# Pacing the GpSimd queue's indirect DMAs: filler memsets between the late token scatters and between the expert result scatters

A Trainium2 kernel in raw Bass, reviewed for correctness before it was run.

## The reference

~~~python
import numpy as np
import jax
import jax.numpy as jnp
def _softmax(x, axis=-1):
    return jax.nn.softmax(x, axis=axis)
def _gelu(x):
    return jax.nn.gelu(x, approximate=True)
def _silu(x):
    return jax.nn.silu(x)
def _sigmoid(x):
    return jax.nn.sigmoid(x)
def _layernorm(x, axis=-1, eps=1e-05):
    m = jnp.mean(x, axis=axis, keepdims=True)
    v = jnp.var(x, axis=axis, keepdims=True)
    return (x - m) / jnp.sqrt(v + eps)
def _scatter_add(tgt, idx, src, axis=0):
    return tgt.at[idx].add(src)
def _segment_sum(src, seg, n):
    return jax.ops.segment_sum(src, seg, n)
kernel_name = 'mk_audio_tower_d1_tok_audfeat1024_r4_892d62'
def setup_inputs(seed: int=0):
    np.random.seed(seed)
    _w = jnp.asarray
    def _rec_inputs():
        import jax
        import jax.numpy as jnp
        _rk = jax.random.key(seed)
        x = 7.22013e-05 + 1.00017 * jax.random.normal(jax.random.fold_in(_rk, 1), (128, 256, 8), jnp.float32)
        return x
    x = _rec_inputs()
    def _L0_tok_setup():
        import jax, jax.numpy as jnp
        import numpy as np
        B, S, C_IN = (128, 2048, 8)
        PERIOD, N_FILTERS, D_MODEL = (16, 64, 256)
        key = jax.random.key(seed)
        k1, k2, k3, k4 = jax.random.split(key, 4)
        x = jax.random.normal(k1, (B, S, C_IN), dtype=jnp.float32)
        conv_w = jax.random.normal(k2, (C_IN, N_FILTERS, PERIOD), dtype=jnp.float32) * (1.0 / np.sqrt(PERIOD))
        fan_in = N_FILTERS * C_IN
        emb_w = jax.random.normal(k3, (D_MODEL, fan_in), dtype=jnp.float32) * (1.0 / np.sqrt(fan_in))
        emb_b = jax.random.normal(k4, (D_MODEL,), dtype=jnp.float32) * 0.01
        return {'x': x, 'conv_w': conv_w, 'emb_w': emb_w, 'emb_b': emb_b}
    _L0_tok_all = _L0_tok_setup()
    _L0_tok_in = {k: v for k, v in _L0_tok_all.items() if k in ('conv_w', 'emb_w', 'emb_b')}
    del _L0_tok_all
    def _L0_attn_setup():
        import jax, jax.numpy as jnp
        import numpy as np
        DIM = 256
        HEADS = 16
        DIM_HEAD = DIM // HEADS
        LATENT = DIM // 4
        SCALE = DIM_HEAD ** (-0.5)
        key = jax.random.key(seed)
        ks = jax.random.split(key, 8)
        B, S = (2, 512)
        init = lambda k, shape, fan_in: jax.random.normal(k, shape, jnp.float32) * fan_in ** (-0.5)
        return {'x': jax.random.normal(ks[0], (B, S, DIM), jnp.float32), 'Wq': init(ks[1], (DIM, DIM), DIM), 'bq': jnp.zeros((DIM,), jnp.float32), 'Wl': init(ks[2], (DIM, LATENT), DIM), 'bl': jnp.zeros((LATENT,), jnp.float32), 'Wk': init(ks[3], (LATENT, DIM), LATENT), 'bk': jnp.zeros((DIM,), jnp.float32), 'Wv': init(ks[4], (LATENT, DIM), LATENT), 'bv': jnp.zeros((DIM,), jnp.float32), 'Wo': init(ks[5], (DIM, DIM), DIM), 'bo': jnp.zeros((DIM,), jnp.float32)}
    _L0_attn_all = _L0_attn_setup()
    _L0_attn_in = {k: v for k, v in _L0_attn_all.items() if k in ('Wq', 'bq', 'Wl', 'bl', 'Wk', 'bk', 'Wv', 'bv', 'Wo', 'bo')}
    del _L0_attn_all
    def _L0_ffn_setup():
        import jax, jax.numpy as jnp
        import numpy as np
        B, S, H = (1, 512, 256)
        E, K = (16, 4)
        G, TG = (4, 2)
        I_MOE = 128
        N_SH = 2
        SCALE = 2.5
        def _mlp(x, gw, uw, dw):
            return jax.nn.silu(x @ gw.T) * (x @ uw.T) @ dw.T
        def _route(x2d, router_weight, e_bias):
            T = x2d.shape[0]
            scores = jax.nn.sigmoid(x2d @ router_weight.T)
            sc = scores + e_bias[None, :]
            group_scores = jnp.sum(jax.lax.top_k(sc.reshape(T, G, E // G), 2)[0], axis=-1)
            _, gidx = jax.lax.top_k(group_scores, TG)
            gmask = jnp.zeros((T, G), sc.dtype).at[jnp.arange(T)[:, None], gidx].set(1.0)
            smask = jnp.repeat(gmask, E // G, axis=1)
            masked = jnp.where(smask > 0, sc, 0.0)
            _, tidx = jax.lax.top_k(masked, K)
            tw = jnp.take_along_axis(scores, tidx, axis=1)
            tw = tw / (jnp.sum(tw, axis=-1, keepdims=True) + 1e-20)
            tw = tw * SCALE
            return (tidx, tw)
        def _moe_forward(hidden_states, router_weight, e_bias, gate_w, up_w, down_w, sh_gate_w, sh_up_w, sh_down_w):
            orig_shape = hidden_states.shape
            x = hidden_states.reshape(-1, H)
            T = x.shape[0]
            tidx, tw = _route(x, router_weight, e_bias)
            g = jnp.einsum('th,eih->tei', x, gate_w)
            u = jnp.einsum('th,eih->tei', x, up_w)
            h = jax.nn.silu(g) * u
            yo = jnp.einsum('tei,ehi->teh', h, down_w)
            combine = jnp.zeros((T, E), tw.dtype).at[jnp.arange(T)[:, None], tidx].add(tw)
            routed = jnp.einsum('te,teh->th', combine, yo)
            shared = _mlp(hidden_states.reshape(-1, H), sh_gate_w, sh_up_w, sh_down_w)
            return (routed + shared).reshape(orig_shape)
        key = jax.random.key(seed)
        ks = jax.random.split(key, 9)
        s = 0.02
        return {'hidden_states': jax.random.normal(ks[0], (B, S, H), jnp.float32), 'router_weight': jax.random.normal(ks[1], (E, H), jnp.float32) * s, 'e_bias': jnp.zeros((E,), jnp.float32), 'gate_w': jax.random.normal(ks[2], (E, I_MOE, H), jnp.float32) * s, 'up_w': jax.random.normal(ks[3], (E, I_MOE, H), jnp.float32) * s, 'down_w': jax.random.normal(ks[4], (E, H, I_MOE), jnp.float32) * s, 'sh_gate_w': jax.random.normal(ks[5], (N_SH * I_MOE, H), jnp.float32) * s, 'sh_up_w': jax.random.normal(ks[6], (N_SH * I_MOE, H), jnp.float32) * s, 'sh_down_w': jax.random.normal(ks[7], (H, N_SH * I_MOE), jnp.float32) * s}
    _L0_ffn_all = _L0_ffn_setup()
    _L0_ffn_in = {k: v for k, v in _L0_ffn_all.items() if k in ('router_weight', 'e_bias', 'gate_w', 'up_w', 'down_w', 'sh_gate_w', 'sh_up_w', 'sh_down_w')}
    del _L0_ffn_all
    return {'x': x, 'L0_tok_conv_w': _L0_tok_in['conv_w'], 'L0_tok_emb_w': _L0_tok_in['emb_w'], 'L0_tok_emb_b': _L0_tok_in['emb_b'], 'L0_attn_Wq': _L0_attn_in['Wq'], 'L0_attn_bq': _L0_attn_in['bq'], 'L0_attn_Wl': _L0_attn_in['Wl'], 'L0_attn_bl': _L0_attn_in['bl'], 'L0_attn_Wk': _L0_attn_in['Wk'], 'L0_attn_bk': _L0_attn_in['bk'], 'L0_attn_Wv': _L0_attn_in['Wv'], 'L0_attn_bv': _L0_attn_in['bv'], 'L0_attn_Wo': _L0_attn_in['Wo'], 'L0_attn_bo': _L0_attn_in['bo'], 'L0_ffn_router_weight': _L0_ffn_in['router_weight'], 'L0_ffn_e_bias': _L0_ffn_in['e_bias'], 'L0_ffn_gate_w': _L0_ffn_in['gate_w'], 'L0_ffn_up_w': _L0_ffn_in['up_w'], 'L0_ffn_down_w': _L0_ffn_in['down_w'], 'L0_ffn_sh_gate_w': _L0_ffn_in['sh_gate_w'], 'L0_ffn_sh_up_w': _L0_ffn_in['sh_up_w'], 'L0_ffn_sh_down_w': _L0_ffn_in['sh_down_w']}
def reference(x, L0_tok_conv_w, L0_tok_emb_w, L0_tok_emb_b, L0_attn_Wq, L0_attn_bq, L0_attn_Wl, L0_attn_bl, L0_attn_Wk, L0_attn_bk, L0_attn_Wv, L0_attn_bv, L0_attn_Wo, L0_attn_bo, L0_ffn_router_weight, L0_ffn_e_bias, L0_ffn_gate_w, L0_ffn_up_w, L0_ffn_down_w, L0_ffn_sh_gate_w, L0_ffn_sh_up_w, L0_ffn_sh_down_w):
    import jax
    import jax.numpy as jnp
    def _L0_tok_ref(x, conv_w, emb_w, emb_b):
        import jax, jax.numpy as jnp
        import numpy as np
        B, S, C_IN = (128, 2048, 8)
        PERIOD, N_FILTERS, D_MODEL = (16, 64, 256)
        b, s, c = x.shape
        nf, p = (conv_w.shape[1], conv_w.shape[2])
        l = s // p
        patches = x.reshape(b, l, p, c)
        feat = jnp.einsum('blpc,cfp->blcf', patches, conv_w)
        feat = feat.reshape(b, l, c * nf)
        y = jnp.einsum('blk,dk->bld', feat, emb_w) + emb_b
        return jax.nn.relu(y)
    def _L0_attn_ref(x, Wq, bq, Wl, bl, Wk, bk, Wv, bv, Wo, bo):
        import jax, jax.numpy as jnp
        import numpy as np
        DIM = 256
        HEADS = 16
        DIM_HEAD = DIM // HEADS
        LATENT = DIM // 4
        SCALE = DIM_HEAD ** (-0.5)
        B, S, D = x.shape
        H, Dh = (HEADS, DIM_HEAD)
        q = (x @ Wq + bq).reshape(B, S, H, Dh)
        latent = x @ Wl + bl
        k = (latent @ Wk + bk).reshape(B, S, H, Dh)
        v = (latent @ Wv + bv).reshape(B, S, H, Dh)
        scores = jnp.einsum('bihd,bjhd->bhij', q, k) * SCALE
        attn = jax.nn.softmax(scores, axis=-1)
        out = jnp.einsum('bhij,bjhd->bihd', attn, v).reshape(B, S, D)
        out = out @ Wo + bo
        return out
    def _L0_ffn_ref(hidden_states, router_weight, e_bias, gate_w, up_w, down_w, sh_gate_w, sh_up_w, sh_down_w):
        import jax, jax.numpy as jnp
        import numpy as np
        B, S, H = (1, 512, 256)
        E, K = (16, 4)
        G, TG = (4, 2)
        I_MOE = 128
        N_SH = 2
        SCALE = 2.5
        def _mlp(x, gw, uw, dw):
            return jax.nn.silu(x @ gw.T) * (x @ uw.T) @ dw.T
        def _route(x2d, router_weight, e_bias):
            T = x2d.shape[0]
            scores = jax.nn.sigmoid(x2d @ router_weight.T)
            sc = scores + e_bias[None, :]
            group_scores = jnp.sum(jax.lax.top_k(sc.reshape(T, G, E // G), 2)[0], axis=-1)
            _, gidx = jax.lax.top_k(group_scores, TG)
            gmask = jnp.zeros((T, G), sc.dtype).at[jnp.arange(T)[:, None], gidx].set(1.0)
            smask = jnp.repeat(gmask, E // G, axis=1)
            masked = jnp.where(smask > 0, sc, 0.0)
            _, tidx = jax.lax.top_k(masked, K)
            tw = jnp.take_along_axis(scores, tidx, axis=1)
            tw = tw / (jnp.sum(tw, axis=-1, keepdims=True) + 1e-20)
            tw = tw * SCALE
            return (tidx, tw)
        def _moe_forward(hidden_states, router_weight, e_bias, gate_w, up_w, down_w, sh_gate_w, sh_up_w, sh_down_w):
            orig_shape = hidden_states.shape
            x = hidden_states.reshape(-1, H)
            T = x.shape[0]
            tidx, tw = _route(x, router_weight, e_bias)
            g = jnp.einsum('th,eih->tei', x, gate_w)
            u = jnp.einsum('th,eih->tei', x, up_w)
            h = jax.nn.silu(g) * u
            yo = jnp.einsum('tei,ehi->teh', h, down_w)
            combine = jnp.zeros((T, E), tw.dtype).at[jnp.arange(T)[:, None], tidx].add(tw)
            routed = jnp.einsum('te,teh->th', combine, yo)
            shared = _mlp(hidden_states.reshape(-1, H), sh_gate_w, sh_up_w, sh_down_w)
            return (routed + shared).reshape(orig_shape)
        return _moe_forward(hidden_states, router_weight, e_bias, gate_w, up_w, down_w, sh_gate_w, sh_up_w, sh_down_w)
    h = _L0_tok_ref(x, L0_tok_conv_w, L0_tok_emb_w, L0_tok_emb_b)
    h = h + _L0_attn_ref(_layernorm(h, axis=-1), L0_attn_Wq, L0_attn_bq, L0_attn_Wl, L0_attn_bl, L0_attn_Wk, L0_attn_bk, L0_attn_Wv, L0_attn_bv, L0_attn_Wo, L0_attn_bo)
    h = h + _L0_ffn_ref(_layernorm(h, axis=-1), L0_ffn_router_weight, L0_ffn_e_bias, L0_ffn_gate_w, L0_ffn_up_w, L0_ffn_down_w, L0_ffn_sh_gate_w, L0_ffn_sh_up_w, L0_ffn_sh_down_w)
    return h
_drawn_inputs = setup_inputs
def setup_inputs(seed=0):
    import zlib
    import numpy as np
    out = dict(_drawn_inputs(seed))
    spreads = {'L0_attn_bq': (0.0, 0.1),
     'L0_attn_bl': (0.0, 0.1),
     'L0_attn_bk': (0.0, 2.0),
     'L0_attn_bv': (0.0, 0.1),
     'L0_attn_bo': (0.0, 0.1),
     'L0_ffn_e_bias': (0.0, 0.396)}
    factors = {'L0_tok_emb_b': 4.144,
     'L0_ffn_router_weight': 6.527,
     'L0_ffn_gate_w': 3.109,
     'L0_ffn_up_w': 3.096,
     'L0_ffn_down_w': 3.1,
     'L0_ffn_sh_gate_w': 3.1,
     'L0_ffn_sh_up_w': 2.864,
     'L0_ffn_sh_down_w': 2.835}
    for name, (base, spread) in spreads.items():
        noise = np.random.default_rng([zlib.crc32(name.encode()), seed]).standard_normal(out[name].shape)
        drawn = base * np.exp(spread * noise) if base else spread * noise
        out[name] = jnp.asarray(drawn.astype(out[name].dtype))
    for name, factor in factors.items():
        out[name] = (out[name] * factor).astype(out[name].dtype)
    return out
~~~

## The kernel before

This version passed the check below.

Parts that the change does not touch are left out, as marked.

~~~python
from contextlib import ExitStack
import concourse.bass as bass
from concourse import mybir
F32 = mybir.dt.float32
F32R = mybir.dt.float32r
BF16 = mybir.dt.bfloat16
I32 = mybir.dt.int32
U32 = mybir.dt.uint32
ALU = mybir.AluOpType
ACT = mybir.ActivationFunctionType
AX_X = mybir.AxisListType.X
P = 128
TOK = 2048
SEQ = 16
D = 256
KD = D // P
CH = 512
NCH = TOK // CH
NT = CH // P
HC = 256
NHC = TOK // HC
HT = HC // P
NTT = TOK // P
STREAMS = 4
Q = 32
NQ = P // Q
NB = 2 * NQ * HT * 2
NE = 16
NSH = 2
NU = NE + NSH
NGRP, TOPG, TOPK = 4, 2, 4
EPG = NE // NGRP
SCALE = 16 ** -0.5
ROUTE_SCALE = 2.5
EPS = 1e-5
BIG = 3.4028234e38
ROUND, LAST = 1.5 * 2 ** 23, 63.5 / P
R = TOK + P
ROW = D + NE
TILES = 80
PAIRS = TILES // 2
FULL = 32
PAST2, PAST3 = 24, 32
SKIP = 1 << 20
C_BQ, C_BL, C_BK, C_BV, C_EVEN, C_ODD, NCOL = 0, 2, 3, 5, 7, 8, 9
W_Q, W_L, W_K, W_V, W_O, W_R, W_END = 0, 512, 768, 1024, 1280, 1792, 1824
XB, YB, XT = 6, 8, 3
YL, TB, OB = 8, 4, 3
GROUP_OPS, EXPERT_OPS, SLOT_OPS, WEIGHT_OPS, TAB_OPS = 11, 4, 5, 8, (15, 20)
PE_ORDER = """h0.0 h0.1 h0.2 tr1.0 h0.3 lat.0 tr1.1 q.0 lat.1 tr1.2 kv.0 q.1 lat.2 q.2 sc.0 kv.1 tr1.3 kv.2 sc.1 lat.3 sc.2 q.3 pv.0 kv.3 pv.1 wo.0 sc.3
wo.1 h0.4 pv.2 tr2.0 h0.5 lg.0 tr2.1 wo.2 lg.1 pv.3 h0.6 tr1.4 tr1.5 tr2.2 lat.4 wo.3 lg.2 q.4 rank.1 lat.5 kv.4 tr2.3 tr1.6 h0.7 q.5 lg.3
sc.4 lat.6 q.6 tr1.7 kv.5 lat.7 kv.6 rank.3 sc.5 pv.4 sc.6 q.7 wo.4 kv.7 pv.5 sc.7 tr2.4 wo.5 lg.4 pv.6 wo.6 tr2.5 pv.7 lg.5 wo.7 tr2.6 lg.6
gu.0 rank.5 tr2.7 gu.1 lg.7 gu.2 sd.0 gu.3 tab.5 gu.4 rank.7 sd.1 gu.5 sd.2"""
ACT_ORDER = """relu.0 relu.1 xn1.0 relu.2 te1.0 xn1.1 relu.3 late.0 xn1.2 te1.1 qe.0 late.1 xn1.3 te1.2 ve.0 ke.0 late.2 qe.1 qe.2 sel.0 ve.1 ke.1 exp.0
ke.2 sel.1 te1.3 ve.2 p32.0 late.3 exp.1 sel.2 qe.3 p32.1 ps.0 exp.2 ke.3 ps.1 ve.3 p32.2 sel.3 xn2.0 relu.4 exp.3 ps.2 te2.0 xn2.1 relu.5
lge.0 p32.3 te2.1 xn1.4 lge.1 xn1.5 ps.3 xn2.2 relu.6 te1.4 te1.5 te2.2 late.4 xn1.6 lge.2 qe.4 xn2.3 late.5 ve.4 ke.4 te2.3 relu.7 qe.5
lge.3 te1.6 sel.4 late.6 xn1.7 qe.6 te1.7 ve.5 exp.4 late.7 ke.5 p32.4 ve.6 ke.6 sel.5 ps.4 sel.6 exp.5 qe.7 exp.6 ve.7 p32.5 ke.7 p32.6
ps.5 xn2.4 sel.7 te2.4 exp.7 lge.4 ps.6 p32.7 xn2.5 te2.5 ps.7 xn2.6 lge.5 te2.6 lge.6 xn2.7 si.0 te2.7 si.1 lge.7 si.2 si.3 si.4 si.5"""
DVE_ORDER = """ln1.0 ln1.1 ln1.2 ln1.3 iota.0 smx.0 sum.0 brow.0 smx.1 T.0 sum.1 smx.2 T.1 ps2.0 sum.2 ps2.1 dn2.0 T.2 smx.3 dn2.1 sum.3 ps2.2 ln1.4 ln1.5
T.3 dn2.2 rtA.1 ps2.3 ln1.6 rtB.1 dn2.3 sl.1 wj.1 ln1.7 rtA.3 smx.4 rtB.3 sum.4 sl.3 T.4 wj.3 smx.5 ps2.4 smx.6 sum.5 dn2.4 T.5 sum.6 T.6
ps2.5 smx.7 dn2.5 sum.7 ps2.6 T.7 dn2.6 ps2.7 rtA.5 dn2.7 rtB.5 sl.5 gm.0 gm.1 tb.5 gm.2 rtA.7 rtB.7 gm.3 tc.5 sa.0 sl.7 gm.4 sa.1
wj.5 gm.5 sa.2"""
POOL_ORDER = """rs1.0 rs1.1 rs1.2 rs1.3 iota.0 ba.0 ba.1 ba.2 ba.3 rs2.0 rs2.1 rs1.4 rs1.5 rs2.2 rs1.6 ba.4 ba.5 rs2.3 s0.1 rs1.7 ba.6 s1.1 s2.1 ba.7 s3.1 s0.3 rs2.4 s1.3 rs2.5 s2.3 rs2.6 s3.3
rs2.7 s0.5 s1.5 s2.5 s3.5 s0.7 s1.7 s2.7 s3.7"""
COUNT_AT, RUNS_AT, PLACES_AT, VALUES_AT, TURN_AT, TABLE_AT, WEIGHTS_AT = range(1, 8)
SUM_AT = {32 + 2 * c: c for c in range(4)}
ADD_AT = {29 + n: [(n // 2, 2 * (n % 2)), (n // 2, 2 * (n % 2) + 1)] for n in range(11)}
CLEAR_OF = {(0, 0): (4, 4), (0, 1): (5, 4), (0, 3): (7, 5), (1, 1): (8, 6), (1, 2): (8, 7), (1, 3): (8, 8)}
SCATTERED = {('sc', 4): 1, ('sc', 5): 3, ('pv', 5): 5, ('pv', 6): 6, ('pv', 7): 7}
def steps(order):
    for word in order.split():
        name, c = word.split(".")
        yield name, int(c)
def tower(nc, x_t, tok_w, attn_w, ffn_w, cols, rows, tri, ident, out_t, comb_d):
    at = {"end": (nc.sbuf_base + 63) // 64 * 64}
    def sb(name, shape, dt=F32, over=None, skip=0):
        size = 2 if dt == BF16 else 4
        for n in shape[1:]:
            size *= n
        start = at[over] + skip if over else at["end"]
        at[name] = start
        if not over:
            at["end"] += (size + 31) // 32 * 32
        assert start + size <= nc.sbuf_usable_end, (name, start, size)
        return nc.alloc_sbuf_tensor_at(name, shape, dt, offset=start)
    with ExitStack() as ctx:
        def sem(name):
            return ctx.enter_context(nc.semaphore(name))
        def pair(name):
            return sem(name + "0"), sem(name + "1")
        def psum(name, shape):
            return ctx.enter_context(nc.psum_tensor(name, shape, F32))
        xs = nc.dram_tensor("xs", (NE * R + P, ROW), F32, kind="Internal").ap()
        yr = nc.dram_tensor("yr", (TOK * TOPK, D), F32, kind="Internal").ap()
        ffn = sb("ffn", [P, NU, 3 * D])
        aw = sb("aw", [P, W_END])
        xn2t = sb("xn2t", [P, KD, TOK])
        hres = sb("hres", [P, NTT, D])
        w_tok = sb("w_tok", [P, D])
        ident_s = sb("ident_s", [P, P])
        col = sb("col", [P, NCOL])
        bq_s = sb("bq_s", [P, KD])
        bk_e = sb("bk_e", [P, 4, KD])
        pairs_of = sb("pairs_of", [P, 2])
        hmask = sb("hmask", [P, 4])
        row = sb("row", [P, 2 * D + NE])
        row_h = sb("row_h", [2, D], F32R)
        row_2 = sb("row_2", [2, D], F32R)
        one_r = sb("one_r", [2, P], F32R)
        second = sb("second", [2, 1])
        brow = sb("brow", [P, D])
        tri_s = sb("tri_s", [P, NGRP * NGRP])
        even, odd = col[:, C_EVEN:C_EVEN + 1], col[:, C_ODD:C_ODD + 1]
        before = sb("before", [P, P], BF16)
        ones = sb("ones", [P, P], BF16)
        er1 = sb("er1", [P, NE])
        thr = sb("thr", [P, NE])
        upto = sb("upto", [P, NE, NE])
        kcol = sb("kcol", [P, 2])
        tok4 = sb("tok4", [P, NTT])
        rstd = sb("rstd", [P, STREAMS, 2, 6, HT])
        zero = sb("zero", [P, ROW])
        m_bf = sb("m_bf", [P, NTT, NE], BF16)
        m_sum = sb("m_sum", [P, NCH, NE], BF16)
        w_sel = sb("w_sel", [P, NTT, NE])
        wj = sb("wj", [P, NTT, TOPK])
        idx = sb("idx", [P, NTT, TOPK], U32)
        cnt = sb("cnt", [P, 3, NE])
        tab_f = sb("tab_f", [P, 2, 4])
        tab = sb("tab", [1, 2, TILES], I32)
        zrow = sb("zrow", [1, NE], I32)
        tiles_e = sb("tiles_e", [P, 3, NE])
        len_e = sb("len_e", [P, 3, NE])
        sum_e = sb("sum_e", [P, 3, NE])
        at_e = sb("at_e", [P, 3, NE])
        low_e = sb("low_e", [P, 3, NE])
        used_e = sb("used_e", [P, 2, NE])
        mem_e = sb("mem_e", [P, 3, NE])
        past_e = sb("past_e", [P, 3, NE])
        val_e = sb("val_e", [P, 3, NE])
        reg_e = sb("reg_e", [P, NE])
        at["phase"] = at["end"]
        x_s, xn, q_s, xnt, keo, v_s, sd, lat, ot, pt = ([] for _ in range(10))
        for i in range(STREAMS):
            x_s.append(sb(f"x_s{i}", [P, HC]))
            xn.append(sb(f"xn{i}", [P, HT, D]))
            sd.append(sb(f"sd{i}", [P, NB, SEQ], over=f"xn{i}"))
            lat.append(sb(f"lat{i}", [P, P], over=f"xn{i}"))
            q_s.append(sb(f"q_s{i}", [P, KD, HC]))
            xnt.append(sb(f"xnt{i}", [P, KD, HC]))
            ot.append(sb(f"ot{i}", [P, KD, HC], over=f"xnt{i}"))
            keo.append(sb(f"keo{i}", [P, KD, 4, HC]))
            pt.append(sb(f"pt{i}", [P, NB, Q], over=f"keo{i}"))
            v_s.append(sb(f"v_s{i}", [P, HT, D]))
        p32 = [nc.alloc_sbuf_tensor_at(f"p32_{i}", [P, NB, Q], F32, offset=at[f"q_s{i}"]) for i in range(STREAMS)]
        emb_s = sb("emb_s", [P, 4 * (D + Q)], over="keo3")
        xn2 = [sb(f"xn2_{i}", [P, HT, ROW]) for i in range(NHC)]
        it = sb("it", [P, 434], I32, over="xn2_7")
        bn = [[sb(f"bn{i}{a}", [P, HT, 6]) for a in range(2)] for i in range(STREAMS)]
        mv = [[sb(f"mv{i}{a}", [P, HT, 2]) for a in range(2)] for i in range(STREAMS)]
        mx = [sb(f"mx{i}", [P, NB]) for i in range(STREAMS)]
        rc = [sb(f"rc{i}", [P, NB]) for i in range(STREAMS)]
        def two(name, shape, dt=F32):
            return [sb(f"{name}{i}", shape, dt) for i in range(2)]
        score = two("score", [P, NT, NE])
        sc = two("sc", [P, NT, NE])
        rg = two("rg", [P, 8, NT, NGRP])
        cmp = two("cmp", [P, 2, NT * NGRP * NGRP])
        masked = two("masked", [P, NT, NE + 8])
        top = two("top", [P, NT, 8])
        found = two("found", [P, NT, NE + 8])
        sel = two("sel", [P, NT, NE])
        slot = two("slot", [P, NT, NE])
        slots = two("slots", [P, NT, 8])
        which = two("which", [P, NT, TOPK, NE])
        jay = two("jay", [P, NT, NE])
        grid = sb("grid", [P, 3, NE, NE], over="keo3", skip=2304)
        at["b"] = at["phase"]
        def after(name, shape, dt=F32):
            t = sb(name, shape, dt, over="b")
            size = 4
            for n in shape[1:]:
                size *= n
            at["b"] += (size + 31) // 32 * 32
            return t
        banks = psum("banks", [P, 8, 512])
        ps = [banks[:, 2 * i:2 * i + 2, :] for i in range(STREAMS)]
        sg_s = after("sg_s", [P, 2, CH])
        h_s = after("h_s", [P, 2, NSH, CH])
        xb = after("xb", [P, XB, 2, ROW])
        xts = after("xts", [P, XT, 2, KD, P])
        g_s = after("g_s", [P, 2, 2, P])
        hb = after("hb", [P, 2, 2, P])
        wgu = after("wgu", [P, 2, 2, 2 * D])
        ys = after("ys", [P, YB, 2, D])
        yidx = after("yidx", [P, YB, 2], U32)
        assert at["b"] <= at["grid"]
        yl = after("yl", [P, YL, TOPK, D])
        out_s = sb("out_s", [P, OB, KD, HC], over="aw")
        part = sb("part", [P, NT, D], over="xn2t")
        acc = sb("acc", [P, TB, D], over="xn2t", skip=4 * TOK)
        assert NT * D <= 3 * CH and TB * D <= 3 * CH and OB * KD * HC <= W_END
        tok_in, small_in, aw_in, dummy_in, zero_in = (sem(x) for x in ("tok_in", "small_in", "aw_in", "dummy_in", "zero_in"))
        x_in, scat, ffn_in = [sem(f"x_in{i}") for i in range(STREAMS)], [sem(f"scat{i}") for i in range(NCH)], sem("ffn_in")
        iotas, consts, masks, pool_consts, half_done = (sem(x) for x in ("iotas", "consts", "masks", "pool_consts", "half_done"))
        wtok_mm, wtok_done, brow_mm, bias_added, brow_done = (sem(x) for x in ("wtok_mm", "wtok_done", "brow_mm", "bias_added", "brow_done"))
        h0_mm, h0_done = sem("h0_mm"), sem("h0_done")
        ln_bn, ln_mv, ln_neg, ln_var, ln_rs, ln_nmr = (pair(x) for x in ("ln_bn", "ln_mv", "ln_neg", "ln_var", "ln_rs", "ln_nmr"))
        xn_done, xn_tr, xnt_done = (pair(x) for x in ("xn_done", "xn_tr", "xnt_done"))
        lat_mm, lat_done, q_mm, q_done = (sem(x) for x in ("lat_mm", "lat_done", "q_mm", "q_done"))
        kv_mm, k_done, v_done = (sem(x) for x in ("kv_mm", "k_done", "v_done"))
        sc_mm, sc_even, sc_done, sm_max, sm_sub, sm_exp, sm_sum, sm_rc = (
            sem(x) for x in ("sc_mm", "sc_even", "sc_done", "sm_max", "sm_sub", "sm_exp", "sm_sum", "sm_rc"))
        p_done, p_odd, pt_done, pv_half, pv_mm, ot_odd, ot_done = (sem(x) for x in ("p_done", "p_odd", "pt_done", "pv_half", "pv_mm", "ot_odd", "ot_done"))
        wo_mm, h1_done, lg_mm, lg_exp = (sem(x) for x in ("wo_mm", "h1_done", "lg_mm", "lg_exp"))
        route, sel_done, rank_mm, slot_step, slot_done, rows_ready, scattered = (
            sem(x) for x in ("route", "sel_done", "rank_mm", "slot_step", "slot_done", "rows_ready", "scattered"))
        wj_step, wj_done, cnt_mm, tab_step, tab_tr, tab_done, zrow_done = (
            sem(x) for x in ("wj_step", "wj_done", "cnt_mm", "tab_step", "tab_tr", "tab_done", "zrow_done"))
        sh_mm, sh_silu, sh_gated, sh_down, sh_added = (sem(x) for x in ("sh_mm", "sh_silu", "sh_gated", "sh_down", "sh_added"))
        xb_in = [sem(f"xb_in{i}") for i in range(XB)]
        y_out = [sem(f"y_out{i}") for i in range(YB)]
        tx, xt_done, gu_mm, g_done, h_done, dn_mm, y_done, yidx_done = (
            sem(x) for x in ("tx", "xt_done", "gu_mm", "g_done", "h_done", "dn_mm", "y_done", "yidx_done"))
        wgu_done = pair("wgu_done")
        yl_in = [sem(f"yl_in{i}") for i in range(NTT)]
        acc_step, acc_done, part_done, acc_mm, out_done = (sem(x) for x in ("acc_step", "acc_done", "part_done", "acc_mm", "out_done"))
        stored = [sem(f"stored{i}") for i in range(OB)]
        block = ctx.enter_context(nc.Block())
        def bc(ap, n):
            return ap.unsqueeze(len(ap.shape)).to_broadcast([*ap.shape, n])
        def flat(ap):
            return ap.rearrange("p a b -> p (a b)")
        def spread(ap, n):
            return ap.unsqueeze(2).to_broadcast([ap.shape[0], ap.shape[1], n, ap.shape[2]])
        def tile_cols(t):
            return slice(t * P, t * P + P)
        def four(c):
            return slice(c * NT, c * NT + NT)
        def x_bank(p):
            return banks[:, p % 2 * 3, :]
        def gu_bank(p):
            return banks[:, 1 + p % 2, :].rearrange("p (j a n) -> p j a n", j=2, a=2)
        def half_tiles(c):
            return slice(c * HT, c * HT + HT)
        def bank(c, b):
            return banks[:, 2 * (c % STREAMS) + b, :]
        def token_major(b):
            return b.rearrange("p (t d) -> p t d", d=D)
        def sum_bank(c):
            return banks[:, 6 + c % 2, :].rearrange("p (k n) -> p k n", k=KD)
        def gu_columns(expert):
            w = ffn[:, :, :].rearrange("p u n -> p (u n)")
            return w[:, bass.ds((expert + NSH) * 3 * D, 2 * D)]
        def down_columns(expert):
            w = ffn[:, :, :].rearrange("p u n -> p (u n)")
            return w[:, bass.ds((expert + NSH) * 3 * D + 2 * D, D)]
        def sh_banks(n):
            first = n % NSH * (4 if n < NSH * (NCH - 1) else 2)
            return banks[:, first:first + 2, :]
        def sd_bank(j, b):
            return banks[:, 2 + 4 * b if j < NCH - 1 else 4 + b, :]
        def of_pair(i, j0, j1):
            return ps[i].rearrange("p b (x j) -> p (b x) j", j=Q)[:, :, j0:j1]
        def of_head(b, h):
            return b.rearrange("p (x h i) -> p x h i", h=2, i=Q)[:, :, h, :]
        def blocks_of(i, b):
            return ot[i][:, :, :].rearrange("p m (t b r i) -> p (m t) b r i", b=2, r=2, i=Q)[:, :, b, :, :]
        def load_tab(engine, r, a, b, top):
            return nc.values_load_multi_w_load_instructions(
                tab[0:1, r, a:b], engines=[engine], min_val=0, max_val=top,
                skip_runtime_bounds_check_because="the table is clamped to this range where it is made")[1]
        @block.sync
        def _(sp):
            def load_x(c):
                if c >= STREAMS:
                    sp.wait_ge(h0_mm, c - STREAMS + 1)
                sp.dma_start(x_s[c % STREAMS][:, :], x_t[:, c * HC:(c + 1) * HC]).then_inc(x_in[c % STREAMS], 16)
            def load_results(t, pairs):
                for s in range(YB):
                    sp.wait_ge(y_out[s], 32 * (pairs // YB))
                if t >= YL:
                    sp.wait_ge(acc_done, t - YL + 1)
                sp.dma_start(yl[:, t % YL, :, :], yr[t * P * TOPK:(t + 1) * P * TOPK, :].rearrange("(p j) d -> p j d", j=TOPK)).then_inc(yl_in[t], 16)
            sp.dma_start(emb_s[:, :], tok_w).then_inc(tok_in, 16)
            load_x(0)
            sp.dma_start(col[:, :], cols).then_inc(small_in, 16)
            sp.dma_start(row[:, :], rows).then_inc(small_in, 16)
            sp.dma_start(ident_s[:, :], ident).then_inc(small_in, 16)
            sp.dma_start(tri_s[:, :], tri).then_inc(small_in, 16)
            load_x(1)
            sp.dma_start(aw[:, :], attn_w).then_inc(aw_in, 16)
            load_x(2)
# ... lines 294 to 892 left out
                dve.tensor_tensor(mem, mem, past, ALU.subtract)
                follow_t(dve.scalar_tensor_tensor(val, val, float(P), reg_e[:, :].unsqueeze(1).to_broadcast([P, n, NE]), ALU.mult, ALU.add))
            def values(i, n):
                mem, val = mem_e[:, 0:n, :], val_e[:, 0:n, :]
                dve.tensor_tensor(val, val, mem, ALU.mult)
                follow_t(dve.tensor_tensor(mem, mem, thr[:, :].unsqueeze(1).to_broadcast([P, n, NE]), ALU.mult))
                dve.tensor_reduce(tab_f[:, i, 2:3], mem.rearrange("p n e -> p (n e)"), AX_X, ALU.add)
                follow_t(dve.tensor_reduce(tab_f[:, i, 3:4], val.rearrange("p n e -> p (n e)"), AX_X, ALU.add))
                dve.tensor_scalar(tab_f[:, i, 0:1], tab_f[:, i, 2:3], 1.0 / P, float(NE - 1), ALU.mult, ALU.min)
                follow_t(dve.tensor_scalar(tab_f[:, i, 3:4], tab_f[:, i, 3:4], kcol[:, 1:2], 0.0, ALU.add, ALU.min))
                follow_t(dve.tensor_scalar(tab_f[:, i, 1:2], tab_f[:, i, 3:4], float(NE * R), None, ALU.add))
                assert made[0] == sum(TAB_OPS[:i + 1]), made
            def first_tiles(b):
                dve.wait_ge(cnt_mm, 1)
                two, full, three = (tiles_e[:, x, :] for x in range(3))
                dve.tensor_scalar(reg_e[:, :], er1[:, :], -1.0 - NE * R, None, ALU.add)
                dve.tensor_scalar(two, b[:, 0:NE], 1.0 / P, LAST, ALU.mult, ALU.add)
                dve.tensor_scalar(full, b[:, NE:2 * NE], 1.0 / P, -LAST, ALU.mult, ALU.add)
                dve.memset(at_e[:, 0, :], 0.0)
                follow_t(dve.tensor_scalar(three, b[:, NE:2 * NE], 1.0 / P, LAST, ALU.mult, ALU.add))
                whole(tiles_e[:, :, :])
                dve.tensor_copy(at_e[:, 1, :], two)
                follow_t(dve.tensor_tensor(len_e[:, 0, :], two, full, ALU.min))
                follow_t(dve.tensor_tensor(len_e[:, 1, :], full, len_e[:, 0, :], ALU.subtract))
                running(2)
                places(2)
                values(0, 2)
            def other_tiles(b):
                two, three = tiles_e[:, 0, :], tiles_e[:, 2, :]
                num, tot, used = len_e[:, 0:2, :], sum_e[:, 0:2, :], used_e[:, :, :]
                follow_t(dve.tensor_scalar(used, tot, -float(FULL), 0.0, ALU.add, ALU.max))
                follow_t(dve.tensor_tensor(used, used, num, ALU.min))
                follow_t(dve.tensor_tensor(used, num, used, ALU.subtract))
                dve.wait_ge(cnt_mm, 2)
                follow_t(dve.tensor_copy(cnt[:, 0, :], b[:, 0:NE]))
                dve.scalar_tensor_tensor(zrow[0:1, :], cnt[0:1, 0, :], -1.0, er1[0:1, :], ALU.add, ALU.add).then_inc(zrow_done, 1)
                follow_t(dve.tensor_scalar(tiles_e[:, 1, :], cnt[:, 0, :], 1.0 / P, LAST, ALU.mult, ALU.add))
                whole(tiles_e[:, 1, :])
                dve.tensor_copy(at_e[:, 0, :], used_e[:, 0, :])
                dve.tensor_copy(at_e[:, 2, :], three)
                dve.tensor_tensor(len_e[:, 0, :], two, used_e[:, 0, :], ALU.subtract)
                dve.tensor_tensor(len_e[:, 2, :], tiles_e[:, 1, :], three, ALU.subtract)
                follow_t(dve.tensor_tensor(at_e[:, 1, :], two, used_e[:, 1, :], ALU.add))
                follow_t(dve.tensor_tensor(len_e[:, 1, :], three, at_e[:, 1, :], ALU.subtract))
            def where(p, experts):
                dve.wait_ge(xb_in[p % XB], 32 * (p // XB + 1))
                if p >= YB:
                    dve.wait_ge(y_out[p % YB], 32 * (p // YB))
                for j in range(2):
                    last = dve.tensor_copy(yidx[:, p % YB, j:j + 1], xb[:, p % XB, j, :].bitcast(U32)[:, bass.ds(experts[j] + D, 1)])
                last.then_inc(yidx_done, 1)
            def iota_consts():
                dve.wait_ge(iotas, 1)
                dve.tensor_scalar(before[:, :], it[:, 0:P], 0.0, None, ALU.is_gt)
                dve.tensor_scalar(upto[:, :, :].rearrange("p a b -> p (a b)"), it[:, P:P + NE * NE], 0.0, None, ALU.is_ge)
                for dst, at_it in ((er1, 384), (thr, 400), (tok4, 418)):
                    dve.tensor_copy(dst[:, :], it[:, at_it:at_it + NE])
                dve.tensor_copy(kcol[:, :], it[:, 416:418])
            for i in range(STREAMS):
                dve.memset(rstd[:, i, :, 3, :], EPS)
                dve.memset(rstd[:, i, :, 1, :], -0.5)
            for i in range(2):
                dve.memset(masked[i][:, :, NE:NE + 8], -BIG)
            dve.memset(ones[:, :], 1.0)
            dve.memset(second[:, :], -1.0)
            dve.memset(one_r[:, :].bitcast(F32), 1.0).then_inc(consts, 1)
            dve.wait_ge(consts, 1)
            dve.memset(second[0:1, :], 0.0).then_inc(half_done, 1)
            dve.wait_ge(small_in, 64)
            dve.tensor_copy(row_h[:, :], row[0:2, 0:D]).then_inc(half_done, 1)
            dve.wait_ge(half_done, 2)
            dve.scalar_tensor_tensor(row_2[:, :], row_h[:, :].bitcast(F32), second[:, :], row[0:2, 0:D], ALU.mult, ALU.add).then_inc(half_done, 1)
            dve.tensor_scalar(bq_s[:, :], col[:, C_BQ:C_BQ + KD], SCALE, None, ALU.mult)
            for q in range(NQ):
                dve.memset(pairs_of[q * Q:q * Q + Q, 0:1], float(q % 2 == 0))
                last = dve.memset(pairs_of[q * Q:q * Q + Q, 1:2], float(q % 2 == 1))
            last.then_inc(masks, 1)
            dve.wait_ge(masks, 1)
            for a in range(2):
                last = dve.tensor_scalar(hmask[:, 2 * a:2 * a + 2], col[:, C_EVEN:C_ODD + 1], pairs_of[:, a:a + 1], None, ALU.mult)
            last.then_inc(masks, 1)
            dve.wait_ge(masks, 2)
            for h in range(4):
                last = dve.tensor_scalar(bk_e[:, h, :], col[:, C_BK:C_BK + KD], hmask[:, h:h + 1], None, ALU.mult)
            last.then_inc(consts, 1)
            for s, c in steps(DVE_ORDER):
                step(s, c)
            def fetch_gu(p):
                if p == FULL // 2:
                    dve.wait_ge(tab_done, 2)
                held[p] = load_tab(dve.engine, 0, 2 * p, 2 * p + 2, NE - 1)
                if p > 1:
                    dve.wait_ge(gu_mm, p - 1)
                dve.tensor_copy(wgu[:, p % 2, 0, :], gu_columns(held[p][0])).then_inc(wgu_done[0], 1)
            def steps_of(c, j, t):
                if c < NHC - 2:
                    return 2 * 3 * c + 2 * (j - 1) + t % HT + 1
                return 2 * 3 * (NHC - 2) + 4 * (j - 1) + t % NT + 1
            def add_results(c, j, ranks):
                for t in (c * HT, c * HT + 1):
                    if j == 0:
                        dve.wait_ge(sh_added, c // 2 + 1)
                        dve.wait_ge(yl_in[t], 16)
                        if t >= TB:
                            dve.wait_ge(acc_mm, t - TB + 1)
                    else:
                        dve.wait_ge(acc_step, steps_of(c, j, t))
                    dve.scalar_tensor_tensor(acc[:, t % TB, :], yl[:, t % YL, j, :], wj[:, t, j:j + 1], hres[:, t, :] if j == 0 else acc[:, t % TB, :],
                                             ALU.mult, ALU.add).then_inc(acc_done if j == ranks - 1 else acc_step, 1)
            held = {}
            dve.wait_ge(tab_done, 1)
            fetch_gu(0)
            fetch_gu(1)
            for p in range(PAIRS):
                dve.wait_ge(g_done, p + 1)
                if p > 1:
                    dve.wait_ge(dn_mm, p - 1)
                dve.tensor_tensor(hb[:, p % 2, :, :], g_s[:, p % 2, :, :], gu_bank(p)[:, :, 1, :], ALU.mult).then_inc(h_done, 1)
                where(p, held[p])
                if p == COUNT_AT:
                    other_tiles(bank(NHC - 1, 1))
                elif p == RUNS_AT:
                    running(3)
                elif p == PLACES_AT:
                    places(3)
                elif p == VALUES_AT:
                    values(1, 3)
                elif p == TABLE_AT:
                    step("tc", NHC - 1)
                elif p == WEIGHTS_AT:
                    step("wj", NHC - 1)
                if p + 2 < PAIRS:
                    fetch_gu(p + 2)
                for c, j in ADD_AT.get(p, ()):
                    add_results(c, j, TOPK)
            for j in (2, 3):
                add_results(5, j, TOPK)
            for c in (NHC - 2, NHC - 1):
                step("gm", c)
            step("sa", NCH - 1)
            for j in range(TOPK - 1):
                for c in (6, 7):
                    add_results(c, j, TOPK - 1)
        @block.gpsimd
        def _(pool):
            def norm(a, c):
                i, n = c % STREAMS, c + 1
                r = rstd[:, i, a, :, :]
                pool.wait_ge(ln_mv[a], n)
                pool.tensor_tensor(r[:, 0, :], mv[i][a][:, :, 1], r[:, 3, :], ALU.add).then_inc(ln_var[a], 1)
                pool.wait_ge(ln_var[a], n)
                pool.tensor_tensor(r[:, 2, :], r[:, 0, :], r[:, 1, :], ALU.pow).then_inc(ln_rs[a], 1)
                pool.wait_ge(ln_rs[a], n)
                pool.wait_ge(ln_neg[a], n)
                pool.tensor_tensor(r[:, 5, :], r[:, 4, :], r[:, 2, :], ALU.mult).then_inc(ln_nmr[a], 1)
            def step(s, c):
                if s in ("rs1", "rs2"):
                    norm(int(s == "rs2"), c)
                elif s == "iota":
                    iotas_of()
                elif s == "ba":
                    add_bias(c)
                else:
                    scatter(c // 2, int(s[1]))
            def add_bias(c):
                if c == 0:
                    pool.wait_ge(brow_done, 1)
                pool.wait_ge(xn_done[0], c + 1)
                out = hres[:, half_tiles(c), :]
                pool.tensor_tensor(out, out, brow[:, :].unsqueeze(1).to_broadcast([P, HT, D]), ALU.add).then_inc(bias_added, 1)
            def scatter(c, t):
                pool.wait_ge(rows_ready, c + 1)
                if (c, t) in CLEAR_OF:
                    scores, values = CLEAR_OF[c, t]
                    pool.wait_ge(sc_mm, scores)
                    pool.wait_ge(pv_mm, values)
                for j in range(TOPK):
                    pool.indirect_dma_start(xs, bass.IndirectOffsetOnAxis(ap=idx[:, c * NT + t, j:j + 1], axis=0), xn2[2 * c + t // HT][:, t % HT, :], None,
                                            bounds_check=NE * R - 1, oob_is_err=False).then_inc(scat[c], 16)
                pool.sem_inc(scattered, 1)
            def iotas_of():
                for pattern, base, per_row, a, n in (([[1, P]], 0, -1, 0, P), ([[1, NE], [-1, NE]], 0, 0, P, NE * NE), ([[R, NE]], 1, 0, 384, NE),
                                                     ([[P, NE]], 0, 0, 400, NE), ([[0, 1]], 0, 1, 416, 1), ([[0, 1]], 0, P, 417, 1),
                                                     ([[TOPK * P, NTT]], 0, TOPK, 418, NTT)):
                    last = pool.iota(it[:, a:a + n], pattern, base=base, channel_multiplier=per_row)
                last.then_inc(iotas, 1)
            pool.memset(zero[:, 0:D], 0.0)
            pool.iota(zero[:, D:ROW].bitcast(I32), [[1, NE]], base=SKIP, channel_multiplier=NE).then_inc(pool_consts, 1)
            pool.wait_ge(consts, 1)
            for s, c in steps(POOL_ORDER):
                step(s, c)
            for p in range(PAIRS):
                pool.wait_ge(yidx_done, p + 1)
                pool.wait_ge(y_done, p + 1)
                for j in range(2):
                    pool.indirect_dma_start(yr, bass.IndirectOffsetOnAxis(ap=yidx[:, p % YB, j:j + 1], axis=0), ys[:, p % YB, j, :], None,
                                            bounds_check=TOK * TOPK - 1, oob_is_err=False).then_inc(y_out[p % YB], 16)
def kernel(**inputs):
    import numpy as np
    import concourse.bacc as bacc
    from concourse.bass_utils import run_bass_kernel_spmd
    g = {k: np.asarray(v) for k, v in inputs.items()}
    C, F, PER = g["L0_tok_conv_w"].shape
    x = g["x"].reshape(TOK, PER, C).transpose(2, 1, 0).reshape(P, TOK)
    emb = g["L0_tok_emb_w"].T.reshape(C // 2, P, D).transpose(1, 0, 2).reshape(P, -1)
    conv = np.zeros((P, C // 2, 2, PER), np.float32)
    for ch in range(C):
        conv[(ch % 2) * F:(ch % 2) * F + F, ch // 2, ch % 2] = g["L0_tok_conv_w"][ch]
    tok = np.concatenate([emb, conv.reshape(P, -1)], 1)
    def halves(w):
        return w.reshape(KD, P, -1).transpose(1, 0, 2).reshape(P, -1)
    twice = lambda a, axis: np.concatenate([a, a], axis)
    attn = np.concatenate([halves(g["L0_attn_Wq"]), halves(twice(g["L0_attn_Wl"], 1)), twice(g["L0_attn_Wk"], 0),
                           twice(g["L0_attn_Wv"], 0), halves(g["L0_attn_Wo"]), halves(g["L0_ffn_router_weight"].T)], 1)
    experts = []
    for e in range(NSH):
        s = slice(e * P, e * P + P)
        experts.append((g["L0_ffn_sh_gate_w"][s], g["L0_ffn_sh_up_w"][s], g["L0_ffn_sh_down_w"][:, s]))
    for e in range(NE):
        experts.append((g["L0_ffn_gate_w"][e], g["L0_ffn_up_w"][e], g["L0_ffn_down_w"][e]))
    ffn = np.stack([np.concatenate([halves(a.T), halves(b.T), d.T], 1) for a, b, d in experts])
    half = (np.arange(P) // SEQ) % 2
    cols = np.concatenate([g["L0_attn_bq"].reshape(KD, P).T, twice(g["L0_attn_bl"], 0)[:, None], g["L0_attn_bk"].reshape(KD, P).T,
                           g["L0_attn_bv"].reshape(KD, P).T, (half == 0)[:, None], (half == 1)[:, None]], 1)
    rows = np.concatenate([g["L0_tok_emb_b"], g["L0_attn_bo"], g["L0_ffn_e_bias"]])
    tri = np.tril(np.ones((NGRP, NGRP)), -1).ravel()
    arrays = {"x_t": x, "tok_w": tok, "attn_w": attn, "ffn_w": ffn, "cols": cols, "rows": np.broadcast_to(rows, (P, rows.size)),
              "tri": np.broadcast_to(tri, (P, tri.size)), "ident": np.eye(P)}
    arrays = {k: np.ascontiguousarray(a, dtype=np.float32) for k, a in arrays.items()}
    nc = bacc.Bacc("TRN2", target_bir_lowering=False, num_devices=1)
    args = [nc.dram_tensor(n, a.shape, F32, kind="ExternalInput").ap() for n, a in arrays.items()]
    out = nc.dram_tensor("out_t", (D, TOK), F32, kind="ExternalOutput").ap()
    comb_d = nc.dram_tensor("comb_d", (NE, CH), F32, kind="Internal").ap()
    tower(nc, *args, out.rearrange("(k p) n -> p k n", p=P), comb_d)
    r = run_bass_kernel_spmd(nc, [arrays], core_ids=[0])
    return np.ascontiguousarray(r.results[0]["out_t"].T).reshape(TOK // SEQ, SEQ, D)
~~~

## The change

The GpSimd queue issues the indirect DMAs that scatter normalised token rows to their experts and, later, the expert results back to token order. The change spaces these out. After each indirect DMA of the last two token chunks, and after each result scatter, the Pool engine clears a small scratch tile called `idle`, so that descriptor generation leaves gaps for other traffic. The scratch tile is private, nothing reads it, and no semaphore value changes.

~~~diff
--- before.py
+++ after.py
@@ -119,8 +119,9 @@
         kcol = sb("kcol", [P, 2])
         tok4 = sb("tok4", [P, NTT])
         rstd = sb("rstd", [P, STREAMS, 2, 6, HT])
         zero = sb("zero", [P, ROW])
+        idle = sb("idle", [P, D])
         m_bf = sb("m_bf", [P, NTT, NE], BF16)
         m_sum = sb("m_sum", [P, NCH, NE], BF16)
         w_sel = sb("w_sel", [P, NTT, NE])
         wj = sb("wj", [P, NTT, TOPK])
@@ -1059,8 +1060,10 @@
                     pool.wait_ge(brow_done, 1)
                 pool.wait_ge(xn_done[0], c + 1)
                 out = hres[:, half_tiles(c), :]
                 pool.tensor_tensor(out, out, brow[:, :].unsqueeze(1).to_broadcast([P, HT, D]), ALU.add).then_inc(bias_added, 1)
+            def pause():
+                pool.memset(idle[:, :], 0.0)
             def scatter(c, t):
                 pool.wait_ge(rows_ready, c + 1)
                 if (c, t) in CLEAR_OF:
                     scores, values = CLEAR_OF[c, t]
@@ -1068,8 +1071,10 @@
                     pool.wait_ge(pv_mm, values)
                 for j in range(TOPK):
                     pool.indirect_dma_start(xs, bass.IndirectOffsetOnAxis(ap=idx[:, c * NT + t, j:j + 1], axis=0), xn2[2 * c + t // HT][:, t % HT, :], None,
                                             bounds_check=NE * R - 1, oob_is_err=False).then_inc(scat[c], 16)
+                    if c >= 2:
+                        pause()
                 pool.sem_inc(scattered, 1)
             def iotas_of():
                 for pattern, base, per_row, a, n in (([[1, P]], 0, -1, 0, P), ([[1, NE], [-1, NE]], 0, 0, P, NE * NE), ([[R, NE]], 1, 0, 384, NE),
                                                      ([[P, NE]], 0, 0, 400, NE), ([[0, 1]], 0, 1, 416, 1), ([[0, 1]], 0, P, 417, 1),
@@ -1086,8 +1091,9 @@
                 pool.wait_ge(y_done, p + 1)
                 for j in range(2):
                     pool.indirect_dma_start(yr, bass.IndirectOffsetOnAxis(ap=yidx[:, p % YB, j:j + 1], axis=0), ys[:, p % YB, j, :], None,
                                             bounds_check=TOK * TOPK - 1, oob_is_err=False).then_inc(y_out[p % YB], 16)
+                    pause()
 def kernel(**inputs):
     import numpy as np
     import concourse.bacc as bacc
     from concourse.bass_utils import run_bass_kernel_spmd
~~~

## The check

The check is the build for the chip, then a run in the instruction-level simulator with its race detector on. The run must end, and the outputs must be finite and agree with the reference within bounds. The ways it can end:

A. it passes
B. a data race: two accesses to the same memory (SBUF, PSUM or DRAM) that nothing orders, a PSUM bank conflict among them
C. a semaphore race: a wait that different increments can meet, or an increment or clear that is not ordered with a wait and can change what the wait sees
D. deadlock or hang: instructions wait on each other for ever, whether the build finds the cycle, the simulator stops, or the run times out
E. NaN or inf turns up in an output or on the way
F. wrong values: finite, but they differ from the reference by more than the check allows
G. a read of memory that was never written or still holds another tile's data, or an access out of bounds
H. the build refuses the kernel: no space, an operand or instruction that the hardware rules do not allow, or a check of the builder such as low-precision accumulation
I. the chip stops the program with an error

## The review, before the run

The change adds one SBUF tile, `idle = sb("idle", [P, D])`, and one instruction, `pool.memset(idle[:, :], 0.0)`. The memset is issued from `scatter` when `c >= 2` and from the final `PAIRS` loop. The trip counts are 2 chunks × 4 token tiles × 4 ranks = 32 memsets, plus 40 × 2 = 80, so 112 in all.

**SBUF space.** `idle` costs 256 × 4 = 1,024 bytes per partition.
- Summing the `sb` calls in order, the fixed part before `phase` ends at 110,944 bytes above the base.
- The four streams add 4 × 17,408, and `xn2` adds 17,408.
- The small statistics and routing tiles bring the end to 208,480. With `idle` it is 209,504.
- The Trainium skill's page on SBUF gives 224 KiB less 16 KiB of descriptor scratch, which is 212,992. That leaves 3,488 bytes for whatever lies below `nc.sbuf_base`. The build assert should hold unless that base is unusually large.

**Overlays.** `idle` is allocated before `at["phase"]`, so every later tile moves by the same 1,024 bytes.
- The second-phase tiles checked by `assert at["b"] <= at["grid"]` end at phase + 60,224. `grid` starts at phase + 61,696. The difference does not change.
- `out_s`, `part` and `acc` lie over `aw` and `xn2t`, which come before `idle` and do not move.
- The shift is a multiple of 32 and of 64, so alignment holds.
- No tile is laid over `idle`, and the name is new.

**Semaphores.** `pause` neither waits nor increments.
- `scat[c]` still gets 16 per DMA and `y_out[p % YB]` still gets 32 per pair. `scattered` still gets one increment per token tile.
- `pool.sem_inc(scattered, 1)` stays after the four DMAs of its tile. A delayed increment can only make its waiters later.

**Deadlock.** A memset that depends on nothing adds no edge to the wait graph. The `CLEAR_OF` waits and `POOL_ORDER` are unchanged.

**Buffers in flight.** `idx`, `xn2`, `ys` and `yidx` keep the same readers and the same guards, for example `pool.wait_ge(y_done, p + 1)` and `pool.wait_ge(yidx_done, p + 1)`. A slower Pool stretches lifetimes, but reuse is gated by the same counts.

**Operand legality.** The destination is float32 in SBUF over 128 partitions, and GpSimd already runs `pool.memset(zero[:, 0:D], 0.0)`.

**Values and uninitialised reads.** `idle` is never read, so it cannot reach the output.

**Least trusted place: repeated writes to `idle`.** Inside the `j` loop, two memsets on one engine write the same bytes with no wait between them. This is the only new conflict.
- Evidence for a report: the DVE setup writes `second[:, :]`, waits with `dve.wait_ge(consts, 1)`, and only then rewrites `second[0:1, :]`.
- Evidence against: the version that passed relies on in-order completion within an engine. On Pool, several iotas share one `last.then_inc(iotas, 1)`, and the `zero` memset is covered by the following iota's `pool_consts`.
- That version also has a same-engine write after read. In `values`, `tensor_tensor(val, val, mem, ...)` is followed without a wait by an op that overwrites `mem`.
- A model with in-order starts and in-order completions accepts both habits. It flags only a read that follows an unfinished write, and it orders write after write.
- The Trainium skill's GPSIMD reference has each core serve its own sixteen partitions and warns of reads of partitions that a different core wrote. These memsets have identical footprints, so each core rewrites only its own partitions, in its own order.

The suspicion is not fully closed, because the code shown has no unsynchronised same-engine write-after-write that already passed. The balance still favours acceptance.

Chances: A 0.59, B 0.32, C 0.01, D 0.01, E 0.01, F 0.01, G 0.01, H 0.03, I 0.01.

Forecast: A

## The result

The version failed with a data race.

~~~text
RaceCondition: Single-core race (core 0)
WRITE(idle_76) without proper synchronization with prior op WRITE(idle_76) which is Pool instruction #104, but this WRITE is only synchronized with Pool instructions through #101.
Prior Instruction I-8589 :  PL Memset out=[dt.float32@idle_76_set:[[256, 128], [1, 256]]] mode=Const constant=0 
Current Instruction I-8593 :  PL Memset out=[dt.float32@idle_76_set:[[256, 128], [1, 256]]] mode=Const constant=0 
~~~

## The repair

A later version passed the same check. Against the failing version:

~~~diff
--- before.py
+++ after.py
@@ -1,9 +1,10 @@
+import itertools
 from contextlib import ExitStack
 import concourse.bass as bass
 from concourse import mybir
 F32 = mybir.dt.float32
 F32R = mybir.dt.float32r
 BF16 = mybir.dt.bfloat16
 I32 = mybir.dt.int32
 U32 = mybir.dt.uint32
 ALU = mybir.AluOpType
@@ -221,18 +222,19 @@
         sh_mm, sh_silu, sh_gated, sh_down, sh_added = (sem(x) for x in ("sh_mm", "sh_silu", "sh_gated", "sh_down", "sh_added"))
         xb_in = [sem(f"xb_in{i}") for i in range(XB)]
         y_out = [sem(f"y_out{i}") for i in range(YB)]
         tx, xt_done, gu_mm, g_done, h_done, dn_mm, y_done, yidx_done = (
             sem(x) for x in ("tx", "xt_done", "gu_mm", "g_done", "h_done", "dn_mm", "y_done", "yidx_done"))
         wgu_done = pair("wgu_done")
         yl_in = [sem(f"yl_in{i}") for i in range(NTT)]
         acc_step, acc_done, part_done, acc_mm, out_done = (sem(x) for x in ("acc_step", "acc_done", "part_done", "acc_mm", "out_done"))
         stored = [sem(f"stored{i}") for i in range(OB)]
+        paused = sem("paused")
         block = ctx.enter_context(nc.Block())
         def bc(ap, n):
             return ap.unsqueeze(len(ap.shape)).to_broadcast([*ap.shape, n])
         def flat(ap):
             return ap.rearrange("p a b -> p (a b)")
         def spread(ap, n):
             return ap.unsqueeze(2).to_broadcast([ap.shape[0], ap.shape[1], n, ap.shape[2]])
         def tile_cols(t):
             return slice(t * P, t * P + P)
@@ -1055,20 +1057,22 @@
                     add_bias(c)
                 else:
                     scatter(c // 2, int(s[1]))
             def add_bias(c):
                 if c == 0:
                     pool.wait_ge(brow_done, 1)
                 pool.wait_ge(xn_done[0], c + 1)
                 out = hres[:, half_tiles(c), :]
                 pool.tensor_tensor(out, out, brow[:, :].unsqueeze(1).to_broadcast([P, HT, D]), ALU.add).then_inc(bias_added, 1)
+            pauses = itertools.count(1)
             def pause():
-                pool.memset(idle[:, :], 0.0)
+                pool.memset(idle[:, :], 0.0).then_inc(paused, 1)
+                pool.wait_ge(paused, next(pauses))
             def scatter(c, t):
                 pool.wait_ge(rows_ready, c + 1)
                 if (c, t) in CLEAR_OF:
                     scores, values = CLEAR_OF[c, t]
                     pool.wait_ge(sc_mm, scores)
                     pool.wait_ge(pv_mm, values)
                 for j in range(TOPK):
                     pool.indirect_dma_start(xs, bass.IndirectOffsetOnAxis(ap=idx[:, c * NT + t, j:j + 1], axis=0), xn2[2 * c + t // HT][:, t % HT, :], None,
                                             bounds_check=NE * R - 1, oob_is_err=False).then_inc(scat[c], 16)
~~~

## Which parts matter

Each of these was run through the same check:

- only the part of the repair at lines 1 to 1 (from `from contextlib import ExitStack`) of the failing version: failed with a data race, as before
- only the part of the repair at lines 230 to 230 (from `block = ctx.enter_context(nc.Block())`) of the failing version: failed with a data race, as before
- the repair without its part at lines 1064 to 1065 (from `def pause():`) of the failing version: failed with a data race, as before

## Why

**The lines at fault.** `pause()` was `pool.memset(idle[:, :], 0.0)`: every call writes the same 128 × 256 float32 bytes, with no increment and no wait. `scatter` calls it once per `j` when `c >= 2`, and the last `PAIRS` loop calls it twice per pair.

**The order of events.** In `POOL_ORDER` the first step that reaches a pause is `s0.5`, which becomes `scatter(2, 0)` because `5 // 2` is 2.

1. `pool.wait_ge(rows_ready, c + 1)` is passed. The `CLEAR_OF` waits do not apply, since its keys stop at chunk 1.
2. At `j = 0` an indirect DMA is issued, then the first memset of `idle`.
3. At `j = 1` a second indirect DMA is issued, then the second memset of the same bytes.

Nothing between the two memsets waits on anything. The first memset signals no semaphore, and Pool waits for nothing issued after it, so no wait stands for its completion.

**How the message follows.** The check keeps track of the latest Pool instruction that a wait has shown to be complete. The step before `s0.5` is `rs2.7`, whose last self-wait on Pool work is `pool.wait_ge(ln_rs[a], n)`, covering the `pow`. After it come the multiply, the first DMA and the first memset.

If the `pow` is #101 and DMAs are counted, the memset is #104. That matches "only synchronized with Pool instructions through #101" and fits the first pair. The absolute numbers were not reproduced, because the counting rule of the tool is not shown.

The message shows that program order on Pool alone does not count as order between two writes of the same bytes. In `values`, `dve.tensor_tensor(val, val, mem, ALU.mult)` is followed without a wait by an instruction that itself reads `mem` and overwrites it in place. That write after read passed before the change.

**What removes it.** The repair rewrites `pause()` as `pool.memset(idle[:, :], 0.0).then_inc(paused, 1)` followed by `pool.wait_ge(paused, next(pauses))`. The counter starts at 1. Call number n therefore waits for n, and only the memsets of `idle` increment `paused`. There are 2 × 4 × 4 = 32 calls in the scatters and 40 × 2 = 80 in the last loop, so the waits run from 1 to 112. Each memset is known complete before the next is issued.

The runs of parts decide which edit matters. The import alone and the semaphore alone fail as before. The repair without the edit of `pause()` also fails as before. The edit at `def pause():` is the working part, and the other two only supply the names it uses.

This is a real ordering, not a way around the check. It cures the reported conflict, although the conflict could not change any output: every write stores zero and no shown line reads `idle`.

**What is not settled.** No run split the increment from the wait. By reading, the increment without the wait would still fail (not run). Giving each pause its own unshared bytes would also avoid the overlap (not run), but space is limited. No run shows whether pairs in the last loop would be reported on their own. They have the same shape, with nothing between the pauses of `j = 0` and `j = 1` but a DMA issue.

## On a chip

Probably only the checker objects: by the code, both memsets store the same zero over the same bytes and no line shown reads `idle`, so either order leaves the same result. The Trainium skill's "GPSIMD Engine Reference" says each core serves its own sixteen partitions and that completion does not hold back the next Pool instruction, so the two may overlap in time across cores, but no core writes another's partitions here.

## The review in hindsight

The review found the exact place, "two memsets on one engine write the same bytes with no wait between them", gave B 0.32, and then chose A.

The step that went wrong is "It flags only a read that follows an unfinished write, and it orders write after write." That rule was assumed. The write after read in `values` says nothing about write after write. The shared `last.then_inc(iotas, 1)` shows only that a later completion vouches for earlier ones once someone waits on it; here nobody waits.

A precedent of the right kind was already quoted: `dve.wait_ge(consts, 1)` stands between `dve.memset(second[:, :], -1.0)` and `dve.memset(second[0:1, :], 0.0)`. DVE waits there for its own earlier work, and the next instruction only overwrites. A self-wait before a pure overwrite is strong evidence that such an order must be made explicit. The review also noted that the code shown has no unsynchronised same-engine write after write that already passed, so nothing shown supported its assumption.

Its findings that the semaphore counts and waits were unchanged agree with the result.

## What to carry to other kernels

When a change adds a scratch write that runs more than once, look for a wait between one write and the next, even if both are on one engine and nothing reads the bytes. In this run of the check, queue order on Pool alone did not order two writes of the same bytes. A write after read that passed is no evidence for a write after write. Here a semaphore on the scratch write itself, with its own engine waiting for the running count, was the part of the repair that removed the report.
